# A change to a kernel

A Trainium2 kernel in raw Bass for eight cores. Each change is traced through the code before it is run; then its result is given, and at the end why.

## The inputs

From the reference program:

~~~python
kernel_name = 'mk_prb_d1_jaxref_1024_3732dc'
def setup_inputs(seed: int = 0):
    np.random.seed(seed)
    _w = jnp.asarray
    def _L0_attn_setup():
        import jax, jax.numpy as jnp
        import numpy as np
        B, T, D, H = (4, 2048, 1024, 16)
        HD = D // H
        def l2_norm(x, eps=1e-12):
            return x / jnp.maximum(jnp.linalg.norm(x, axis=-1, keepdims=True), eps)
        key = jax.random.key(seed)
        ks = jax.random.split(key, 11)
        std = 0.02
        w = lambda k, shape: jax.random.normal(k, shape, jnp.float32) * std
        return dict(x=jax.random.normal(ks[0], (B, T, D), jnp.float32), Wq=w(ks[1], (D, D)), Wk=w(ks[2], (D, D)), Wv=w(ks[3], (D, D)), Wgamma=w(ks[4], (D, H)), Wf1=w(ks[5], (D, HD)), Wf2=w(ks[6], (HD, D)), Wog1=w(ks[7], (D, HD)), Wog2=w(ks[8], (HD, D)), norm_w=jnp.ones((D,), jnp.float32), Wo=w(ks[9], (D, D)))
    _L0_attn_in = _L0_attn_setup()
    def _L0_ffn_setup():
        import jax, jax.numpy as jnp
        import numpy as np
        D_IN, D_HID = (1024, 4096)
        def _ternary(key, shape):
            return jax.random.randint(key, shape, -1, 2).astype(jnp.float32)
        def _tlin(x, w, s):
            return jnp.einsum('bsi,oi->bso', x, w) * s
        key = jax.random.key(seed)
        ks = jax.random.split(key, 12)
        inv = lambda fan: 1.0 / np.sqrt(fan).astype(np.float32)
        return {'x': jax.random.normal(ks[0], (4, 2048, D_IN), dtype=jnp.float32), 'w1_w': _ternary(ks[1], (D_HID, D_IN)), 'w1_s': jax.random.uniform(ks[2], (D_HID,), dtype=jnp.float32) * inv(D_IN), 'w2_w': _ternary(ks[3], (D_HID, D_IN)), 'w2_s': jax.random.uniform(ks[4], (D_HID,), dtype=jnp.float32) * inv(D_IN), 'h1_w': _ternary(ks[5], (D_HID, D_HID)), 'h1_s': jax.random.uniform(ks[6], (D_HID,), dtype=jnp.float32) * inv(D_HID), 'h2_w': _ternary(ks[7], (D_HID, D_HID)), 'h2_s': jax.random.uniform(ks[8], (D_HID,), dtype=jnp.float32) * inv(D_HID), 'w3_w': _ternary(ks[9], (D_IN, D_HID)), 'w3_s': jax.random.uniform(ks[10], (D_IN,), dtype=jnp.float32) * inv(D_HID)}
    _L0_ffn_in = _L0_ffn_setup()
    _d = {
        "L0_attn_x": _L0_attn_in["x"],
        "L0_attn_Wq": _L0_attn_in["Wq"],
        "L0_attn_Wk": _L0_attn_in["Wk"],
        "L0_attn_Wv": _L0_attn_in["Wv"],
        "L0_attn_Wgamma": _L0_attn_in["Wgamma"],
        "L0_attn_Wf1": _L0_attn_in["Wf1"],
        "L0_attn_Wf2": _L0_attn_in["Wf2"],
        "L0_attn_Wog1": _L0_attn_in["Wog1"],
        "L0_attn_Wog2": _L0_attn_in["Wog2"],
        "L0_attn_norm_w": _L0_attn_in["norm_w"],
        "L0_attn_Wo": _L0_attn_in["Wo"],
        "L0_ffn_w1_w": _L0_ffn_in["w1_w"],
        "L0_ffn_w1_s": _L0_ffn_in["w1_s"],
        "L0_ffn_w2_w": _L0_ffn_in["w2_w"],
        "L0_ffn_w2_s": _L0_ffn_in["w2_s"],
        "L0_ffn_h1_w": _L0_ffn_in["h1_w"],
        "L0_ffn_h1_s": _L0_ffn_in["h1_s"],
        "L0_ffn_h2_w": _L0_ffn_in["h2_w"],
        "L0_ffn_h2_s": _L0_ffn_in["h2_s"],
        "L0_ffn_w3_w": _L0_ffn_in["w3_w"],
        "L0_ffn_w3_s": _L0_ffn_in["w3_s"],
    }
    _x0 = _d["L0_attn_x"]
    _d["L0_attn_x"] = jax.random.normal(jax.random.fold_in(jax.random.key(seed), 1), (8, 4096, 1024), dtype=_x0.dtype)
    del _x0
    return _d
~~~

## The kernel

This version passes the check below. Parts that the changes do not touch are left out, as marked.

~~~python
import numpy as np
import ml_dtypes
import concourse.bass as bass
import concourse.mybir as mybir
from concourse.bass_utils import run_bass_kernel_spmd
from contextlib import ExitStack
BF16 = mybir.dt.bfloat16
F32 = mybir.dt.float32
AF = mybir.ActivationFunctionType
ALU = mybir.AluOpType
AX = mybir.AxisListType
BND = ml_dtypes.bfloat16
T, D, NH, HD, CH = 4096, 1024, 16, 64, 64
BT = 1024
NB = T // BT
NT = T // 128
SBK = 16
def _tile_ocp(w):
    din, dout = w.shape
    dc, oc = din // 128, dout // 128
    return np.ascontiguousarray(
        w.reshape(dc, 128, oc, 128).transpose(2, 1, 0, 3).reshape(oc, 128, dc * 128))
def host_prepare(inputs):
    g = lambda n: np.ascontiguousarray(np.asarray(inputs[n], dtype=np.float32))
    cm = {}
# ... lines 26 to 32 left out
    for nm, k in (("s1", "L0_ffn_w1_s"), ("s2", "L0_ffn_w2_s"),
                  ("sh1", "L0_ffn_h1_s"), ("sh2", "L0_ffn_h2_s"),
                  ("s3", "L0_ffn_w3_s")):
        cm[nm] = np.ascontiguousarray(g(k).reshape(-1, 128).T)
    by_half = np.arange(1024).reshape(8, 2, 64).transpose(1, 0, 2).reshape(-1)
    for nm, k in (("wq", "L0_attn_Wq"), ("wk", "L0_attn_Wk")):
        cm[nm] = np.ascontiguousarray(g(k).reshape(8, 128, 1024))
# ... lines 40 to 47 left out
    cm["actc"] = np.tile(np.array([[1e-5, 1.0, 4e-5, 0.0]], np.float32), (128, 1))
# ... lines 49 to 51 left out
        np.concatenate([np.concatenate([su, iu], 1)] * 2, 0)).astype(BND)
    lc = np.zeros((128, 128), np.float32)
    lc[0:64, 0:64] = iu
    lc[64:128, 64:128] = iu
    cm["lcum"] = lc.astype(BND)
    cm["ident"] = np.eye(128).astype(BND)
    sel = np.zeros((128, 2), np.float32)
    sel[63, 0] = sel[127, 1] = 1.0
    cm["sel"] = sel.astype(BND)
    cm["lcum2"] = (lc + np.eye(128, dtype=np.float32)).astype(BND)
    xs = [np.ascontiguousarray(np.asarray(inputs["L0_attn_x"][b], np.float32)) for b in range(8)]
    return cm, xs
def declare_io(nc):
    d = {}
    def di(name, shape, dtype, kind="ExternalInput"):
        d[name] = nc.dram_tensor(name, list(shape), dtype, kind=kind).ap()
    di("x", (T, D), F32)
    di("xT", (D, T), F32)
    for nm in ("wq", "wk", "wv"):
        di(nm, (8, 128, 1024), F32)
    di("wgam", (128, 128), F32)
    di("f1og1", (128, 1024), F32)
    di("f2og2", (128, 1024), F32)
    di("w12", (16, 128, 4096), F32)
    di("h1t", (32, 128, 4096), F32)
    di("h2t", (32, 128, 4096), F32)
    di("w3t", (8, 128, 4096), F32)
    di("wot", (8, 128, 1024), F32)
    for nm, n in (("s1", 32), ("s2", 32), ("sh1", 32), ("sh2", 32), ("s3", 8), ("nw", 8)):
        di(nm, (128, n), F32)
    di("actc", (128, 4), F32)
    di("mask", (128, 128), BF16)
    di("lcum", (128, 128), BF16)
    di("ident", (128, 128), BF16)
    di("sel", (128, 2), BF16)
    di("lcum2", (128, 128), BF16)
    di("y", (8, 128, T), F32, kind="ExternalOutput")
    for nm in ("hd1", "hd2", "hd3"):
        di(nm, (32, 128, T), BF16, kind="Internal")
    di("pd", (64, 2, 64, 8, 64), BF16, kind="Internal")
    for nm in ("nd", "ed"):
        di(nm, (64, 16, 64, 64), BF16, kind="Internal")
    di("fmd", (NT, 128, 2048), BF16, kind="Internal")
    di("vd", (64, 2, 64, 512), BF16, kind="Internal")
    di("kd", (64, 2, 64, 512), BF16, kind="Internal")
    di("ond", (8, 128, T), BF16, kind="Internal")
    return d
def unit_places():
    pre, place, tail = list(range(16)), {}, []
    n = 16
    for tk in range(NT):
        b = tk // 8
        cnt = ((1, 1, 0, 1, 1, 1, 1), (1, 1, 1, 1, 1, 1, 2), (1, 1, 1, 1, 1, 1, 2), (1, 1, 0, 1, 1, 1, 1))[b]
        for k in range(7):
            place[tk, k] = list(range(n, n + cnt[k]))
            n += cnt[k]
    tail = list(range(n, 256))
    return pre, place, tail
def build_program():
    nc = bass.Bass("TRN2", target_bir_lowering=False)
    io = declare_io(nc)
    stack = ExitStack()
    PRE, PLACE, TAIL = unit_places()
    def unit_ot(nu):
        u = nu % 64
        return (u // 2, u % 2) if nu >= 4 else (u % 2, u // 2)
    def sem(name):
        return stack.enter_context(nc.semaphore("s_" + name))
    def sem2(name):
        return [sem(name + "0"), sem(name + "1")]
    def sem3(name):
        return [sem(name + "0"), sem(name + "1"), sem(name + "2")]
    def sem4(name):
        return [sem(name + "%d" % i) for i in range(4)]
    def sb(name, shape, dtype, st):
        return st.enter_context(nc.sbuf_tensor(name, shape, dtype))
    with stack:
        lcum = sb("c_lcum", [128, 128], BF16, stack)
        lcum2 = sb("c_lcum2", [128, 128], BF16, stack)
        mask = sb("c_mask", [128, 128], BF16, stack)
        ident = sb("c_ident", [128, 128], BF16, stack)
        sel = sb("c_sel", [128, 2], BF16, stack)
        actc = sb("c_actc", [128, 4], F32, stack)
        s1c = sb("c_s1", [128, 32], F32, stack)
        s2c = sb("c_s2", [128, 32], F32, stack)
        sh1c = sb("c_sh1", [128, 32], F32, stack)
        sh2c = sb("c_sh2", [128, 32], F32, stack)
        s3c = sb("c_s3", [128, 8], F32, stack)
        nwc = sb("c_nw", [128, 8], F32, stack)
# ... lines 141 to 146 left out
        dn01 = stack.enter_context(nc.psum_tensor("dn01", [128, 1024], F32))
        b23 = stack.enter_context(nc.psum_tensor("b23", [128, 1024], F32))
        b45 = stack.enter_context(nc.psum_tensor("b45", [128, 1024], F32))
        b67 = stack.enter_context(nc.psum_tensor("b67", [128, 1024], F32))
# ... lines 151 to 155 left out
            gkb = sb("gkb", [128, 1024], BF16, st)
            em = sb("em", [128, 1024], BF16, st)
            ep = sb("ep", [128, 1024], BF16, st)
            ea = sb("ea", [128, 1024], BF16, st)
            za = sb("za", [128, 1024], F32, st)
# ... lines 161 to 180 left out
        HB = [sb("HB%d" % i, [128, 32 * BT], BF16, stack) for i in range(2)]
        with ExitStack() as st:
            E = sb("E", [128, 4096], F32, st)
            N = sb("N", [128, 4096], BF16, st)
# ... lines 185 to 208 left out
        E_STORES = 8 * SBK
        s_const, s_pw, s_wqkv = sem("const"), sem("pw"), sem3("wqkv")
        s_wl = sem3("wl")
        s_xl, s_bn, s_mv, s_lnr, s_rs, s_xnm, s_xT = (
            sem2("xl"), sem("bn"), sem("mv"), sem("lnr"), sem("rs"), sem("xnm"), sem("xt"))
        s_id, s_xp, s_actc = sem("id"), [sem("xp%d" % i) for i in range(6)], sem("actc")
        s_z, s_zc, s_q, s_qa, s_k, s_ka, s_ksq = (
            sem("z"), sem("zc"), sem("q"), sem("qa"), sem("k"), sem("ka"), sem("ksq"))
        s_ss, s_ssm, s_rl, s_rn, s_kn = sem("ss"), sem("ssm"), sem("rl"), sem("rn"), sem("kn")
        s_gm, s_ga, s_gp, s_v, s_vc, s_vs = (
            sem("gm"), sem("ga"), sem("gp"), sem("v"), sem("vc"), sem2("vs"))
        s_gk, s_abs, s_ez, s_ln1, s_mn, s_gkb = (
            sem("gk"), sem("abs"), sem("ez"), sem("ln1"), sem("mn"), sem("gkb"))
        s_c1, s_c2, s_ep, s_em, s_ea = sem("c1"), sem("c2"), sem("ep"), sem("em"), sem("ea")
        s_kb, s_eg, s_ab, s_pk = sem("kb"), sem("eg"), sem("ab"), sem("pk")
        s_xe, s_pT, s_fk, s_fa, s_fq = sem("xe"), sem("pT"), sem("fk"), sem("fa"), sem("fq")
        s_dm, s_dc, s_ks, s_fs = sem("dm"), sem("dc"), sem2("ks"), sem2("fs")
        s_oT, s_oe = sem("oT"), sem("oe")
        s_ap, s_ape, s_ns = sem("ap"), sem("ape"), sem("ns")
        s_l1a, s_l1b, s_l1t, s_l1h = sem("l1a"), sem("l1b"), sem("l1t"), sem("l1h")
        s_hs, s_hl, s_hm, s_hg = sem2("hs"), sem2("hl"), sem("hm"), sem("hg")
        s_nl, s_inv, s_e16, s_es = sem("nl"), sem("inv"), sem("e16"), sem("es")
        s_rr, s_bi = sem2("rr"), sem("bi")
# ... lines 232 to 239 left out
        def chunk_place(h):
            c, pos = h // 7, h % 7
            return (c, pos) if c < 64 else (None, pos)
        def pe_unit(e, nu, both=True):
            b, u = nu // 64, nu % 64
            oc, ts = unit_ot(nu)
            slot, bk = nu // 4, nu % 2
            r = ring[slot % 3]
            w = (oc % 2) * 2048
            if nu % 4 == 0:
                e.wait_ge(s_wl[slot % 3], SBK * (slot // 3 + 1))
            if nu == 0:
                e.wait_ge(s_xe, 4)
            if nu == 2 or (u == 0 and b):
                e.wait_ge(s_xe, 8 * (b + 1))
            if nu >= 2:
                e.wait_ge(s_l1t, nu - 1)
            for dc in range(8):
                mm = e.matmul(dn01[:, bk * 512:bk * 512 + 512], r[:, w + dc * 128:w + dc * 128 + 128],
                              xn[b % 2][:, dc, ts * 512:ts * 512 + 512], start=(dc == 0), stop=(dc == 7))
            mm.then_inc(s_l1a, 1)
            if not both:
                return
            pe_unit_b(e, nu)
        def pe_unit_b(e, nu):
            b, u = nu // 64, nu % 64
            oc, ts = unit_ot(nu)
            bk = nu % 2
            r = ring[nu // 4 % 3]
            if nu >= 2:
                e.wait_ge(s_l1h, nu - 1)
            w = (oc % 2) * 2048 + 1024
            for dc in range(8):
                mm = e.matmul(b23[:, bk * 512:bk * 512 + 512], r[:, w + dc * 128:w + dc * 128 + 128],
                              xn[b % 2][:, dc, ts * 512:ts * 512 + 512], start=(dc == 0), stop=(dc == 7))
            mm.then_inc(s_l1b, 1)
        def pe_proj(e, tk, kind):
            b, c0 = tk // 8, (tk % 8) * 128
            for hf in range(2):
                for dc in range(8):
                    mm = e.matmul(b45[:, hf * 512:hf * 512 + 512], xn[b % 2][:, dc, c0:c0 + 128],
                                  wqkv[:, kind, dc, hf * 512:hf * 512 + 512], start=(dc == 0), stop=(dc == 7))
            return mm
        def pe_xnt(e, j):
            P = b45 if j >= 8 or j % 2 == 0 else b67
            e.wait_ge(s_xnm, j + 1)
            if 2 <= j < 8:
                e.wait_ge(s_xe, j - 1)
            for dc in range(8):
                mm = e.matmul(P[:, dc * 128:dc * 128 + 128], xnt_of(j)[:, dc * 128:dc * 128 + 128], ident[:],
                              start=True, stop=True)
            mm.then_inc(s_xT, 1)
        def pe_pack(e, tk, kind):
            if kind == 0:
# ... lines 294 to 300 left out
            for p in range(8):
                m = kind * 1024 + p * 128
                mm = e.matmul(b67[:, p * 128:p * 128 + 128], pack[tk % 2][:, m:m + 128], ident[:],
                              start=True, stop=True)
            mm.then_inc(s_pT, 1)
        def pe_dec(e, tk):
            e.wait_ge(s_ep, tk + 1)
            for p in range(8):
                mm = e.matmul(b67[:, 528 + 2 * p:530 + 2 * p], ep[:, p * 128:p * 128 + 128], sel[:],
                              start=True, stop=True, skip_group_check=True)
            mm.then_inc(s_dm, 1)
        def pe_ap(e, tk, half):
            F = fm[tk % 2]
            for pl in range(4):
                p = half * 4 + pl
                for hp in range(2):
                    r0 = hp * 64
                    o0 = hp * 512 + pl * 128
                    for c in range(2):
                        mm = e.matmul(b67[c * 64:c * 64 + 64, o0:o0 + 128], F[r0:r0 + 64, p, c * 64:c * 64 + 64],
                                      F[r0:r0 + 64, 8 + p:24:8, c * 64:c * 64 + 64],
                                      start=True, stop=True, tile_position=(r0, c * 64), skip_group_check=True)
            mm.then_inc(s_ap, 1)
        def tensor_p1(e):
            e.wait_ge(s_id, SBK)
            for j in range(4):
                pe_xnt(e, j)
            for nu in PRE[0:2]:
                pe_unit(e, nu)
            for j in range(4, 8):
                pe_xnt(e, j)
            for nu in PRE[2:]:
                pe_unit(e, nu)
            e.wait_ge(s_const, 10 * SBK)
            for tk in range(NT):
                b, c0 = tk // 8, (tk % 8) * 128
                if tk % 8 == 0:
                    e.wait_ge(s_xe, 8 * (b + 1))
                if tk:
                    e.wait_ge(s_ep, tk)
                    e.wait_ge(s_em, tk)
                else:
                    e.wait_ge(s_wqkv[0], 8 * SBK)
                pe_proj(e, tk, 0).then_inc(s_q, 1)
                if tk:
                    e.wait_ge(s_ea, tk)
                if tk % 4 == 0:
                    if tk == 0:
                        e.wait_ge(s_pw, 3 * SBK)
                    for dc in range(8):
                        mm = e.matmul(b67[:, 0:512], f1og1[:, dc * 128:dc * 128 + 128],
                                      xn[b % 2][:, dc, c0:c0 + 512], start=(dc == 0), stop=(dc == 7))
                    mm.then_inc(s_z, 1)
                for dc in range(8):
                    mm = e.matmul(b67[:, 512:528], xn[b % 2][:, dc, c0:c0 + 128], wgam[:, dc * 16:dc * 16 + 16],
# ... lines 356 to 361 left out
                if tk:
                    e.wait_ge(s_zc, tk // 4 + 1)
                    e.wait_ge(s_ga, tk + 1)
                    e.wait_ge(s_dc, tk)
                    pe_pack(e, tk - 1, 0)
# ... lines 367 to 401 left out
                if tk:
                    e.wait_ge(s_ape, 2 * tk - 1)
                    pe_ap(e, tk - 1, 1)
                for nu in PLACE[tk, 5]:
                    pe_unit(e, nu)
                e.wait_ge(s_gkb, tk + 1)
                if tk + 8 < NT:
                    e.wait_ge(s_xe, tk + 9)
                for hf in range(2):
                    mm = e.matmul(b45[:, hf * 512:hf * 512 + 512], lcum[:], gkb[:, hf * 512:hf * 512 + 512],
                                  start=True, stop=True)
                mm.then_inc(s_c1, 1)
                if tk:
                    e.wait_ge(s_ape, 2 * tk)
                else:
                    e.wait_ge(s_ga, 1)
                for hf in range(2):
                    mm = e.matmul(b67[:, hf * 512:hf * 512 + 512], lcum2[:], gkb[:, hf * 512:hf * 512 + 512],
                                  start=True, stop=True)
                mm.then_inc(s_c2, 1)
                for nu in PLACE[tk, 6]:
                    pe_unit(e, nu)
            for k, nu in enumerate(TAIL):
                pe_unit(e, nu)
                if k == 1:
                    e.wait_ge(s_ea, NT)
                    pe_dec(e, NT - 1)
                if k == 2:
                    e.wait_ge(s_dc, NT)
# ... lines 431 to 438 left out
                if k == 6:
                    e.wait_ge(s_ape, 2 * NT - 1)
                    pe_ap(e, NT - 1, 1)
        def pe_half_group(e, Gd, half):
# ... lines 443 to 460 left out
        def tensor_p2(e):
            for Gd in range(256):
                pe_half_group(e, Gd, 0)
                pe_half_group(e, Gd, 1)
# ... lines 465 to 524 left out
        def pe_ot(e, tk, hf):
            if hf == 0:
                e.wait_ge(s_on, tk + 1)
            if tk or hf:
                e.wait_ge(s_oe, 2 * tk + hf)
            for i in range(4):
                m = hf * 512 + i * 128
                mm = e.matmul(b67[:, 512 + i * 128:640 + i * 128], gt[tk % 2][:, m:m + 128], ident[:],
                              start=True, stop=True, skip_group_check=True)
            mm.then_inc(s_oT, 1)
        def turn_place(h):
            t, q = h // 14 - 1, h % 14
            return (t, q - 4) if 0 <= t < NT and q in (4, 5) else (None, None)
        def tensor_p3(e):
            for h in range(512):
                pe_half_group(e, 256 + h // 2, h % 2)
                c, pos = chunk_place(h)
                if c is not None:
                    pe_chain(e, c, pos)
                tk, hf = turn_place(h)
                if tk is not None:
                    pe_ot(e, tk, hf)
# ... lines 547 to 579 left out
        def xb_of(j):
            return xb[j % 2] if j >= 6 else (xb[0], xb[1], za, mn, ksq, kn)[j]
        def xnt_of(j):
            return xnt[j % 2] if j >= 6 else (xnt[0], xnt[1], em, ep, ea, gkb)[j]
        def dve_ln_stats(e, j):
            x = xb_of(j)
            if j < 8:
                e.wait_ge(s_xp[j % 6], SBK * (j // 6 + 1))
            else:
                e.wait_ge(s_xl[j % 2], SBK * (j // 2 - 3))
            if j:
                e.wait_ge(s_mv, j)
            e.bn_stats(st6[:, 0:6], x[:, 0:512]).then_inc(s_bn, 1)
            e.bn_stats(st6[:, 6:12], x[:, 512:1024]).then_inc(s_bn, 1)
            e.wait_ge(s_bn, 2 * (j + 1))
            if j >= 2:
                e.wait_ge(s_xnm, j - 1)
            e.bn_aggr(mv[:, (j % 2) * 2:(j % 2) * 2 + 2], st6[:]).then_inc(s_mv, 1)
        def dve_ln_norm(e, j):
            e.wait_ge(s_rs, j + 1)
            e.wait_ge(s_mv, j + 1)
            if j >= 6:
                e.wait_ge(s_xT, j - 5 if j < 8 else j - 1)
            e.tensor_scalar(xnt_of(j)[:], xb_of(j)[:], mv[:, (j % 2) * 2:(j % 2) * 2 + 1],
                            rst[:, j % 2:j % 2 + 1], op0=ALU.subtract, op1=ALU.mult).then_inc(s_xnm, 1)
        def dve_unit(e, nu):
            oc, ts = unit_ot(nu)
            bk, O = nu % 2, (nu // 64) * 32 + oc
            e.wait_ge(s_l1b, nu + 1)
            e.wait_ge(s_l1t, nu + 1)
            if ts == 0 and O >= 2:
                e.wait_ge(s_hs[O % 2], SBK * (O // 2))
            e.scalar_tensor_tensor(hst[O % 2][:, ts * 512:ts * 512 + 512], b23[:, bk * 512:bk * 512 + 512],
                                   s2c[:, oc:oc + 1], tsl[bk][:], op0=ALU.mult, op1=ALU.mult).then_inc(s_l1h, 1)
        def dve_ape(e, tk, half):
            n = 2 * tk + half
            e.wait_ge(s_ap, n + 1)
            if half == 0 and tk:
                e.wait_ge(s_ns, 12 * SBK * tk)
            e.tensor_tensor(npt[:, half].rearrange("p a h t -> p h a t"),
                            b67[:].rearrange("p (h a t) -> p h a t", h=8, a=2),
                            mask[:].rearrange("p (a t) -> p a t", a=2).unsqueeze(1).broadcast_to((128, 8, 2, 64)),
                            op=ALU.mult).then_inc(s_ape, 1)
        def dve_fm(e, tk, kind):
            pb = tk % 2
            e.wait_ge(s_pT, 3 * tk + kind + 1)
            if kind == 2 and tk >= 2:
                e.wait_ge(s_fs[pb], SBK * (tk // 2))
            e.tensor_copy(fm[pb][:, kind * 8:kind * 8 + 8, :].rearrange("p a b -> p (a b)"),
                          b67[:]).then_inc(s_fk if kind == 0 else s_fq, 1)
        def vector_p1(e):
            for j in range(9):
                if j < 8:
                    dve_ln_stats(e, j)
                if j:
                    dve_ln_norm(e, j - 1)
            e.wait_ge(s_const, 10 * SBK)
            for nu in PRE[0:2]:
                dve_unit(e, nu)
            dve_ln_stats(e, 8)
            dve_ln_norm(e, 8)
            for nu in PRE[2:]:
                dve_unit(e, nu)
            for tk in range(NT):
                pb, j = tk % 2, tk + 9
                if j < NT:
# ... lines 646 to 648 left out
                if tk:
                    dve_fm(e, tk - 1, 0)
                e.wait_ge(s_ksq, tk + 1)
                if tk:
                    e.wait_ge(s_rl, tk)
                e.reduce_sum(ss[:], h16(ksq[:]), axis=AX.X).then_inc(s_ss, 1)
                e.wait_ge(s_ss, tk + 1)
                e.tensor_scalar(ss[:], ss[:], 1e-24, None, op0=ALU.max).then_inc(s_ssm, 1)
                if PLACE[tk, 2]:
                    for nu in PLACE[tk, 1]:
                        dve_unit(e, nu)
                e.wait_ge(s_ga, tk + 1)
                if tk:
                    e.wait_ge(s_eg, tk)
                e.tensor_scalar(gp[:], tg[:], -0.5, -0.5, op0=ALU.mult, op1=ALU.add).then_inc(s_gp, 1)
                e.wait_ge(s_v, tk + 1)
                if tk >= 2:
                    e.wait_ge(s_vs[pb], 2 * SBK * (tk // 2))
                e.tensor_copy(vb[pb][:], b45[:]).then_inc(s_vc, 1)
                for nu in PLACE[tk, 2] or PLACE[tk, 1]:
                    dve_unit(e, nu)
                if tk:
                    dve_fm(e, tk - 1, 2)
                e.wait_ge(s_abs, tk + 1)
                if tk:
                    e.wait_ge(s_gkb, tk)
                e.tensor_scalar(mn[:], b45[:], 0.0, None, op0=ALU.min).then_inc(s_mn, 1)
                if tk:
                    dve_ape(e, tk - 1, 0)
                e.wait_ge(s_mn, tk + 1)
                e.wait_ge(s_ln1, tk + 1)
                if tk:
                    e.wait_ge(s_c2, tk)
                e.tensor_tensor(gkb[:], mn[:], za[:], op=ALU.subtract).then_inc(s_gkb, 1)
                e.wait_ge(s_rn, tk + 1)
                e.wait_ge(s_ka, tk + 1)
                if tk:
                    e.wait_ge(s_ab, tk)
                e.tensor_tensor(h16(kn[:]), h16(kb[pb][:]), rn[:].unsqueeze(-1).broadcast_to((128, 16, 64)),
                                op=ALU.mult).then_inc(s_kn, 1)
                if j < NT:
                    dve_ln_norm(e, j)
                for nu in PLACE[tk, 3] + PLACE[tk, 4]:
                    dve_unit(e, nu)
                if tk:
                    dve_ape(e, tk - 1, 1)
                for nu in PLACE[tk, 5]:
                    dve_unit(e, nu)
                e.wait_ge(s_em, tk + 1)
                e.wait_ge(s_kn, tk + 1)
                if tk >= 2:
                    e.wait_ge(s_pT, 3 * (tk - 1))
                    e.wait_ge(s_ks[pb], 2 * SBK * (tk // 2))
                e.tensor_tensor(pack[pb][:, 0:1024], kn[:], em[:], op=ALU.mult).then_inc(s_kb, 1)
                e.wait_ge(s_kb, tk + 1)
                e.tensor_copy(kt[pb][:].rearrange("p (h a b) -> p a h b", h=2, a=8),
                              pack[pb][:, 0:1024].rearrange("p (a h b) -> p a h b", h=2, a=8)).then_inc(s_kt, 1)
                e.wait_ge(s_ea, tk + 1)
                e.wait_ge(s_gp, tk + 1)
                e.tensor_tensor(h16(ea[:]), h16(ea[:]), gp[:].unsqueeze(-1).broadcast_to((128, 16, 64)),
                                op=ALU.mult).then_inc(s_eg, 1)
                e.wait_ge(s_ep, tk + 1)
                e.wait_ge(s_qa, tk + 1)
                e.tensor_tensor(pack[pb][:, 2048:3072], qb[pb][:], ep[:], op=ALU.mult).then_inc(s_pk, 1)
                e.wait_ge(s_eg, tk + 1)
                e.tensor_tensor(pack[pb][:, 1024:2048], kn[:], ea[:], op=ALU.mult).then_inc(s_ab, 1)
                for nu in PLACE[tk, 6]:
                    dve_unit(e, nu)
# ... lines 717 to 770 left out
        def dve_gstat(e, tk):
            g = gt[tk % 2]
            e.wait_ge(s_gm2[tk % 2], 4 * SBK * (tk // 2 + 1))
            if tk:
                e.wait_ge(s_gv, tk)
            e.bn_stats(gst[:, 0:6], g[:, 0:512]).then_inc(s_gb, 1)
            e.bn_stats(gst[:, 6:12], g[:, 512:1024]).then_inc(s_gb, 1)
            e.wait_ge(s_gb, 2 * (tk + 1))
            if tk:
                e.wait_ge(s_on, tk)
            e.bn_aggr(gmv[:], gst[:]).then_inc(s_gv, 1)
        def dve_oln(e, tk):
            g = gt[tk % 2]
            e.wait_ge(s_gr, tk + 1)
            e.wait_ge(s_gv, tk + 1)
            e.tensor_scalar(g[:], g[:], gmv[:, 0:1], grs[:, 0:1],
                            op0=ALU.subtract, op1=ALU.mult).then_inc(s_on, 1)
        def vector_p3(e):
            e.wait_ge(s_es, E_STORES)
            e.memset(Sst[:], 0.0).then_inc(s_bi, 1)
            e.wait_ge(s_bi, 1)
            for h in range(452):
                c, pos = chunk_place(h)
                if c is not None:
                    dve_chain(e, c, pos)
                if h == 450:
                    dve_gstat(e, NT - 1)
                if h == 451:
                    dve_oln(e, NT - 1)
        def vector_p4(e):
# ... lines 801 to 805 left out
            for n in range(64):
# ... lines 807 to 812 left out
                e.scalar_tensor_tensor(b, pf[:, ts * 512:ts * 512 + 512], s3c[:, oc:oc + 1], b,
                                       op0=ALU.mult, op1=ALU.add).then_inc(s_y1, 1)
                e.wait_ge(s_y1, n + 1)
                e.wait_ge(s_fW, n + 1)
                e.tensor_tensor(b, b, pw[:, ts * 512:ts * 512 + 512], op=ALU.add).then_inc(s_y, 1)
        def act_rstd(e, j):
            r = rst[:, j % 2:j % 2 + 1]
            e.wait_ge(s_mv, j + 1)
            e.activation(r, mv[:, (j % 2) * 2 + 1:(j % 2) * 2 + 2], AF.Ln, bias=actc[:, 0:1]).then_inc(s_lnr, 1)
            e.wait_ge(s_lnr, j + 1)
            e.activation(r, r, AF.Exp, scale=-0.5).then_inc(s_rs, 1)
        def act_xe(e, j):
            P = b45 if j >= 8 or j % 2 == 0 else b67
            b, c0 = j // 8, (j % 8) * 128
            e.wait_ge(s_xT, j + 1)
            e.copy(xn[b % 2][:, :, c0:c0 + 128], P[:].rearrange("p (a b) -> p a b", a=8)).then_inc(s_xe, 1)
        def act_dec(e, tk):
            e.wait_ge(s_dm, tk + 1)
            e.copy(dec[:, 2 * tk:2 * tk + 2, :].rearrange("q c p -> q p c"),
                   b67[:, 528:544].rearrange("q (p c) -> q p c", c=2)).then_inc(s_dc, 1)
        def act_fa(e, tk):
            pb = tk % 2
            e.wait_ge(s_pT, 3 * tk + 2)
            if tk >= 2:
                e.wait_ge(s_fs[pb], SBK * (tk // 2))
            e.copy(fm[pb][:, 8:16, :].rearrange("p a b -> p (a b)"), b67[:]).then_inc(s_fa, 1)
        def act_unit(e, nu):
            oc, bk = unit_ot(nu)[0], nu % 2
            e.wait_ge(s_l1a, nu + 1)
            if nu >= 2:
                e.wait_ge(s_l1h, nu - 1)
            e.activation(tsl[bk][:], dn01[:, bk * 512:bk * 512 + 512], AF.Silu,
                         scale=s1c[:, oc:oc + 1]).then_inc(s_l1t, 1)
        def act_xload(e, j):
            e.dma_start(out=xb_of(j)[:], in_=io["x"][j * 128:j * 128 + 128, :]).then_inc(s_xp[j % 6], SBK)
        def scalar_p1(e):
# ... lines 849 to 851 left out
                act_xload(e, j)
            e.wait_ge(s_actc, SBK)
            for j in range(8):
                act_rstd(e, j)
                if j in (2, 3):
                    e.wait_ge(s_xnm, j - 1)
                    act_xload(e, j + 4)
                if 0 < j < 5:
                    act_xe(e, j - 1)
            e.wait_ge(s_const, 10 * SBK)
            for nu in PRE[0:2]:
                act_unit(e, nu)
            for j in range(4, 8):
                act_xe(e, j)
            act_rstd(e, 8)
            for nu in PRE[2:]:
                act_unit(e, nu)
            for tk in range(NT):
                pb, j = tk % 2, tk + 9
                e.wait_ge(s_q, tk + 1)
                if tk >= 2:
                    e.wait_ge(s_pk, tk - 1)
                e.activation(qb[pb][:], b45[:], AF.Silu).then_inc(s_qa, 1)
                if tk % 4 == 0:
                    e.wait_ge(s_z, tk // 4 + 1)
                    e.copy(zog[:, tk * 128:tk * 128 + 512], b67[:, 0:512]).then_inc(s_zc, 1)
                e.wait_ge(s_gm, tk + 1)
                if tk:
                    e.wait_ge(s_dm, tk)
                    e.wait_ge(s_gp, tk)
                e.activation(tg[:], b67[:, 512:528], AF.Tanh, scale=0.5).then_inc(s_ga, 1)
                if tk:
                    act_dec(e, tk - 1)
# ... lines 885 to 887 left out
                if tk >= 2:
                    e.wait_ge(s_kn, tk - 1)
                e.activation(kb[pb][:], b45[:], AF.Silu).then_inc(s_ka, 1)
                e.wait_ge(s_ka, tk + 1)
                if tk:
                    e.wait_ge(s_ss, tk)
                e.square(ksq[:], kb[pb][:]).then_inc(s_ksq, 1)
                for nu in PLACE[tk, 1]:
                    act_unit(e, nu)
                if tk:
                    act_fa(e, tk - 1)
                for nu in PLACE[tk, 2]:
                    act_unit(e, nu)
                e.wait_ge(s_gk, tk + 1)
                if tk:
                    e.wait_ge(s_gkb, tk)
                e.activation(za[:], b45[:], AF.Abs).then_inc(s_abs, 1)
                e.wait_ge(s_abs, tk + 1)
                e.activation(za[:], za[:], AF.Exp, scale=-1.0).then_inc(s_ez, 1)
                e.wait_ge(s_ez, tk + 1)
                e.activation(za[:], za[:], AF.Ln, bias=actc[:, 1:2]).then_inc(s_ln1, 1)
                if j < NT:
                    act_rstd(e, j)
                e.wait_ge(s_ssm, tk + 1)
                if tk:
                    e.wait_ge(s_kn, tk)
                e.activation(rn[:], ss[:], AF.Ln).then_inc(s_rl, 1)
                e.wait_ge(s_rl, tk + 1)
                e.activation(rn[:], rn[:], AF.Exp, scale=-0.5).then_inc(s_rn, 1)
                for nu in PLACE[tk, 3]:
                    act_unit(e, nu)
                if tk + 8 < NT:
                    act_xe(e, tk + 8)
                for k in (4, 5):
                    for nu in PLACE[tk, k]:
                        act_unit(e, nu)
                e.wait_ge(s_c1, tk + 1)
                if tk:
                    e.wait_ge(s_pk, tk)
                e.activation(ep[:], b45[:], AF.Exp).then_inc(s_ep, 1)
                if tk:
                    e.wait_ge(s_kb, tk)
                e.activation(em[:], b45[:], AF.Exp, scale=-1.0).then_inc(s_em, 1)
                e.wait_ge(s_c2, tk + 1)
                if tk:
                    e.wait_ge(s_ab, tk)
                e.activation(ea[:], b67[:], AF.Exp).then_inc(s_ea, 1)
                for nu in PLACE[tk, 6]:
                    act_unit(e, nu)
            for k, nu in enumerate(TAIL):
                if k == 0:
                    e.wait_ge(s_v, NT)
                if k < 8:
                    dma_hload(e, 0, 4 * k, 4 * k + 4)
                act_unit(e, nu)
                if k == 1:
# ... lines 944 to 946 left out
        def act_gelu(e, Gd):
            k, G = Gd // 256, Gd % 256
            oc, ts, bk = (G % 64) // 2, G % 2, Gd % 2
            O = 128 + Gd // 2
            e.wait_ge(s_hm, Gd + 1)
            if ts == 0:
                e.wait_ge(s_hs[O % 2], SBK * (O // 2))
            e.activation(hst[O % 2][:, ts * 512:ts * 512 + 512], dn01[:, bk * 512:bk * 512 + 512], AF.Gelu,
                         scale=(sh1c if k == 0 else sh2c)[:, oc:oc + 1]).then_inc(s_hg, 1)
        def act_hstore(e, Gd):
            k, blk, oc, O = 1 + Gd // 256, (Gd % 256) // 64, (Gd % 64) // 2, 128 + Gd // 2
            e.wait_ge(s_hg, Gd + 1)
            e.dma_start(out=hds[k][oc, :, blk * BT:blk * BT + BT], in_=hst[O % 2][:]).then_inc(s_hs[O % 2], SBK)
        def scalar_p2(e):
            for Gd in range(256):
                act_gelu(e, Gd)
                if Gd % 2:
                    act_hstore(e, Gd)
                J, ts = Gd // 2, Gd % 2
                g, q = J // 14, J % 14
                if g < 8 and q in (11, 12):
                    if q == 11 and ts == 0:
                        e.wait_ge(s_inv, 126 * (g + 1))
                    c = ((q - 11) * 2 + ts) * 1024
                    e.copy(N[:, c:c + 1024], E[:, c:c + 1024]).then_inc(s_e16, 1)
        def act_chain(e, c, pos):
            tk, cp = c // 2, c % 2
            if pos == 2:
                e.wait_ge(s_um, c + 1)
                e.copy(Usb[:], b45[:, 0:512]).then_inc(s_U, 1)
                if cp == 0 and tk:
                    act_grs(e, tk - 1)
            if pos == 4:
                e.wait_ge(s_og, c + 1)
                if c:
                    e.wait_ge(s_g, c)
                e.activation(th[:], b45[:, 512:1024], AF.Tanh, scale=0.5).then_inc(s_th, 1)
        def act_oe(e, tk, hf):
            e.wait_ge(s_oT, 2 * tk + hf + 1)
            if hf == 0 and tk:
                e.wait_ge(s_os, SBK * tk)
            e.copy(oT[:, hf * 4:hf * 4 + 4, :].rearrange("p a b -> p (a b)"), b67[:, 512:1024]).then_inc(s_oe, 1)
        def act_grs(e, tk):
            e.wait_ge(s_gv, tk + 1)
            e.activation(grs[:], gmv[:, 1:2], AF.Ln, bias=actc[:, 2:3]).then_inc(s_gl, 1)
            e.wait_ge(s_gl, tk + 1)
            e.activation(grs[:], grs[:], AF.Exp, scale=-0.5).then_inc(s_gr, 1)
# ... lines 994 to 1007 left out
        def slot_free(e, n):
            m = n - 3
            if m < 0:
                return
            if m < 64:
                e.wait_ge(s_l1b, 4 * (m + 1))
            elif m < 320:
                e.wait_ge(s_hm, 2 * (m - 63))
            else:
                e.wait_ge(s_fF, 2 * (m - 319))
        def slot_load(e, n):
            slot_free(e, n)
            if n < 64:
                src = io["w12"][n % 16]
            elif n < 192:
                src = io["h1t"][(n - 64) % 32]
            elif n < 320:
                src = io["h2t"][(n - 192) % 32]
            else:
                src = io["w3t"][(n - 320) % 8]
            e.dma_start(out=ring[n % 3][:], in_=src).then_inc(s_wl[n % 3], SBK)
# ... lines 1029 to 1052 left out
        def sp_hstore(e, O):
            blk, oc = O // 32, O % 32
            e.wait_ge(s_l1h, 2 * (O + 1) if O else 3)
            e.dma_start(out=hds[0][oc, :, blk * BT:blk * BT + BT], in_=hst[O % 2][:]).then_inc(s_hs[O % 2], SBK)
        def dma_hload(e, n, d0, d1):
# ... lines 1058 to 1069 left out
        def sp_units(e, us):
            for nu in us:
                if nu % 2:
                    sp_hstore(e, nu // 2)
        def sp_xload(e, j):
            e.wait_ge(s_xnm, j - 1)
            e.dma_start(out=xb[j % 2][:], in_=io["x"][j * 128:j * 128 + 128, :]).then_inc(s_xl[j % 2], SBK)
        def sp_kd(e, tk):
            pb = tk % 2
            e.wait_ge(s_kt, tk + 1)
            for c in range(2):
                e.dma_start(out=io["kd"][2 * tk + c].rearrange("h s w -> s h w"),
                            in_=kt[pb][c * 64:c * 64 + 64, :].rearrange("p (h w) -> p h w", h=2)).then_inc(s_ks[pb], SBK)
        def sp_fmd(e, tk):
            pb = tk % 2
            e.wait_ge(s_fa, tk + 1)
            e.wait_ge(s_fq, tk + 1)
            e.dma_start(out=io["fmd"][tk], in_=fm[pb][:, 8:24, :].rearrange("p a b -> p (a b)")).then_inc(s_fs[pb], SBK)
        def sp_npt(e, tk):
            e.wait_ge(s_ape, 2 * (tk + 1))
            for c in range(2):
                for hf in range(2):
                    e.dma_start(out=io["pd"][2 * tk + c, :, :, hf * 4:hf * 4 + 4, :].rearrange("h s p t -> s h (p t)"),
                                in_=npt[c * 64:c * 64 + 64, hf, 1].rearrange("s (h p) t -> s h (p t)", h=2)
                                ).then_inc(s_ns, SBK)
                    for hp in range(2):
                        u = hp * 8 + hf * 4
                        e.dma_start(out=io["nd"][2 * tk + c, u:u + 4].rearrange("u s t -> s u t"),
                                    in_=npt[c * 64:c * 64 + 64, hf, 0, hp * 4:hp * 4 + 4, :]).then_inc(s_ns, SBK)
        def sync_p1(e):
            for nm, dst in (("mask", mask), ("lcum", lcum), ("lcum2", lcum2), ("sel", sel), ("nw", nwc),
                            ("s1", s1c), ("s2", s2c), ("sh1", sh1c), ("sh2", sh2c), ("s3", s3c)):
                e.dma_start(out=dst[:], in_=io[nm][:]).then_inc(s_const, SBK)
            sp_xload(e, 8)
            sp_xload(e, 9)
            sp_units(e, PRE)
            for tk in range(NT):
                pb, j = tk % 2, tk + 10
                if j < NT:
                    sp_xload(e, j)
                if tk:
                    sp_kd(e, tk - 1)
                sp_units(e, PLACE[tk, 0])
                sp_units(e, PLACE[tk, 1])
                e.wait_ge(s_vc, tk + 1)
                for c in range(2):
                    e.dma_start(out=io["vd"][2 * tk + c].rearrange("h s w -> s h w"),
                                in_=vb[pb][c * 64:c * 64 + 64, :].rearrange("p (h w) -> p h w", h=2)
                                ).then_inc(s_vs[pb], SBK)
                for k in (2, 3, 4):
                    sp_units(e, PLACE[tk, k])
                if tk:
                    sp_fmd(e, tk - 1)
                    sp_npt(e, tk - 1)
                for k in (5, 6):
                    sp_units(e, PLACE[tk, k])
            for k, nu in enumerate(TAIL):
                if k == 2:
                    sp_kd(e, NT - 1)
                sp_units(e, (nu,))
                if k == 7:
                    sp_fmd(e, NT - 1)
                    sp_npt(e, NT - 1)
                if k == 15:
                    for s, v in ((s_kn, NT), (s_ab, NT), (s_pk, NT), (s_kb, NT), (s_eg, NT), (s_dm, NT),
                                 (s_gkb, NT), (s_c2, NT), (s_ss, NT), (s_ksq, NT), (s_xT, NT), (s_pT, 3 * NT),
                                 (s_vs[0], 32 * SBK), (s_vs[1], 32 * SBK),
                                 (s_ks[0], 32 * SBK), (s_ks[1], 32 * SBK), (s_kt, NT)):
                        e.wait_ge(s, v)
        def sp_nload(e, g):
            if g:
                e.wait_ge(s_es, SBK * g)
            e.dma_start(out=N[:], in_=io["nd"][8 * g:8 * g + 8].rearrange("c u s t -> (c u) (s t)")).then_inc(s_nl, SBK)
        def sp_estore(e, g):
            e.wait_ge(s_e16, 4 * (g + 1))
            e.dma_start(out=io["ed"][8 * g:8 * g + 8].rearrange("c u s t -> (c u) (s t)"), in_=N[:]).then_inc(s_es, SBK)
        def sp_records(e, tk):
# ... lines 1147 to 1150 left out
            for dst, src in ((fmr[tb][:].rearrange("p a b -> p (a b)"), io["fmd"][tk]),
                             (kr[tb][:], io["kd"][c2].rearrange("c h s w -> (h s) c w")),
                             (vr[tb][:], io["vd"][c2].rearrange("c h s w -> (h s) c w")),
                             (pr[tb][:].rearrange("p c a b -> p c (a b)"),
                              io["pd"][c2].rearrange("c h s p t -> (h s) c (p t)"))):
                e.dma_start(out=dst, in_=src).then_inc(s_rr[tb], SBK)
            for c in range(2):
                for hp in range(2):
# ... lines 1159 to 1179 left out
        def sync_p3(e):
            for h in range(512):
# ... lines 1182 to 1187 left out
                J = h // 4
# ... lines 1189 to 1201 left out
        def sp_gmove(e, c):
            tk, cp = c // 2, c % 2
            e.wait_ge(s_g, c + 1)
            if cp == 0 and tk >= 2:
                e.wait_ge(s_oT, 2 * (tk - 1))
            for hp in range(2):
                r0 = 64 - hp * 64
                e.dma_start(out=gt[tk % 2][cp * 64:cp * 64 + 64, hp * 512:hp * 512 + 512],
                            in_=gw[r0:r0 + 64, :]).then_inc(s_gm2[tk % 2], SBK)
        def sp_oln(e, hh, i):
            if hh >= 3:
                e.wait_ge(s_fW, 16 * ((hh - 3) // 2) + 15 + (hh - 3) % 2)
            e.dma_start(out=oln[hh % 3][:, 2 * i:2 * i + 2, :],
                        in_=io["ond"][2 * i:2 * i + 2, :, hh * 512:hh * 512 + 512].rearrange("d f t -> f d t")
                        ).then_inc(s_ol[hh % 3], SBK)
        def sp_fx(e, n):
            m, ts = n // 2, n % 2
            blk, oc = m // 8, m % 8
            if n >= 4:
                e.wait_ge(s_ys[n % 4], SBK * (n // 4))
            t0 = blk * BT + ts * 512
            e.dma_start(out=xy[n % 4], in_=io["xT"][oc * 128:oc * 128 + 128, t0:t0 + 512]).then_inc(s_fx[n % 4], SBK)
# ... lines 1224 to 1246 left out
            def _(e):
                tensor_p1(e)
                tensor_p2(e)
                tensor_p3(e)
                tensor_p4(e)
            @block.vector
            def _(e):
                vector_p1(e)
                vector_p2(e)
                vector_p3(e)
                vector_p4(e)
            @block.scalar
            def _(e):
                scalar_p1(e)
                scalar_p2(e)
                scalar_p3(e)
            @block.gpsimd
            def _(e):
                gpsimd_all(e)
            @block.sync
            def _(e):
                sync_p1(e)
                sync_p2(e)
                sync_p3(e)
                sync_p4(e)
    return nc
def kernel(**inputs):
    cm, xs = host_prepare(inputs)
# ... lines 1275 to 1288 left out
~~~

## The check

Each version is built for the chip and then run in the instruction-level simulator with its race detector on. The run must end, and the outputs must be finite and agree with the reference within bounds. A version can fail by a data race, a semaphore race, a deadlock, NaN or inf, wrong values, a read of memory that it has not written, or a refusal by the build. The simulator fills memory that was never written with NaN and refuses most reads of bytes that still belong to an earlier tile. The race detector takes semaphore waits and drains, with what follows from them, as order. Queue order serves between TensorE's matmuls and transposes, except in the row-tile case below; on another engine it does not order a compute instruction's write after an earlier compute instruction's read, whatever the distance. It also counts as data races, when nothing orders them, two engines on one PSUM bank and 32-partition quadrant, reads included; two matmuls from different row tiles of one tiling mode into one bank and quadrant; and two Pool instructions in which different Q7 cores both read or both write the same 16 partitions, the cores being counted from each operand's start partition. A wait on an engine's compute instruction covers its earlier compute instructions. Most reads of SBUF or PSUM bytes last written under another tensor's name are refused, padding included.

## Change 1, to the kernel above

~~~diff
--- before.py
+++ after.py
@@ -58,7 +58,6 @@
     sel = np.zeros((128, 2), np.float32)
     sel[63, 0] = sel[127, 1] = 1.0
     cm["sel"] = sel.astype(BND)
-    cm["lcum2"] = (lc + np.eye(128, dtype=np.float32)).astype(BND)
     xs = [np.ascontiguousarray(np.asarray(inputs["L0_attn_x"][b], np.float32)) for b in range(8)]
     return cm, xs
 def declare_io(nc):
@@ -84,7 +83,6 @@
     di("lcum", (128, 128), BF16)
     di("ident", (128, 128), BF16)
     di("sel", (128, 2), BF16)
-    di("lcum2", (128, 128), BF16)
     di("y", (8, 128, T), F32, kind="ExternalOutput")
     for nm in ("hd1", "hd2", "hd3"):
         di(nm, (32, 128, T), BF16, kind="Internal")
@@ -127,7 +125,6 @@
         return st.enter_context(nc.sbuf_tensor(name, shape, dtype))
     with stack:
         lcum = sb("c_lcum", [128, 128], BF16, stack)
-        lcum2 = sb("c_lcum2", [128, 128], BF16, stack)
         mask = sb("c_mask", [128, 128], BF16, stack)
         ident = sb("c_ident", [128, 128], BF16, stack)
         sel = sb("c_sel", [128, 2], BF16, stack)
@@ -219,7 +216,7 @@
             sem("gm"), sem("ga"), sem("gp"), sem("v"), sem("vc"), sem2("vs"))
         s_gk, s_abs, s_ez, s_ln1, s_mn, s_gkb = (
             sem("gk"), sem("abs"), sem("ez"), sem("ln1"), sem("mn"), sem("gkb"))
-        s_c1, s_c2, s_ep, s_em, s_ea = sem("c1"), sem("c2"), sem("ep"), sem("em"), sem("ea")
+        s_c1, s_gs, s_ep, s_em, s_ea = sem("c1"), sem("gs"), sem("ep"), sem("em"), sem("ea")
         s_kb, s_eg, s_ab, s_pk = sem("kb"), sem("eg"), sem("ab"), sem("pk")
         s_xe, s_pT, s_fk, s_fa, s_fq = sem("xe"), sem("pT"), sem("fk"), sem("fa"), sem("fq")
         s_dm, s_dc, s_ks, s_fs = sem("dm"), sem("dc"), sem2("ks"), sem2("fs")
@@ -331,7 +328,7 @@
                 pe_xnt(e, j)
             for nu in PRE[2:]:
                 pe_unit(e, nu)
-            e.wait_ge(s_const, 10 * SBK)
+            e.wait_ge(s_const, 9 * SBK)
             for tk in range(NT):
                 b, c0 = tk // 8, (tk % 8) * 128
                 if tk % 8 == 0:
@@ -339,11 +336,12 @@
                 if tk:
                     e.wait_ge(s_ep, tk)
                     e.wait_ge(s_em, tk)
+                    e.wait_ge(s_gs, tk)
                 else:
                     e.wait_ge(s_wqkv[0], 8 * SBK)
                 pe_proj(e, tk, 0).then_inc(s_q, 1)
-                if tk:
-                    e.wait_ge(s_ea, tk)
+                if tk >= 2:
+                    e.wait_ge(s_ape, 2 * (tk - 1))
                 if tk % 4 == 0:
                     if tk == 0:
                         e.wait_ge(s_pw, 3 * SBK)
@@ -411,14 +409,6 @@
                     mm = e.matmul(b45[:, hf * 512:hf * 512 + 512], lcum[:], gkb[:, hf * 512:hf * 512 + 512],
                                   start=True, stop=True)
                 mm.then_inc(s_c1, 1)
-                if tk:
-                    e.wait_ge(s_ape, 2 * tk)
-                else:
-                    e.wait_ge(s_ga, 1)
-                for hf in range(2):
-                    mm = e.matmul(b67[:, hf * 512:hf * 512 + 512], lcum2[:], gkb[:, hf * 512:hf * 512 + 512],
-                                  start=True, stop=True)
-                mm.then_inc(s_c2, 1)
                 for nu in PLACE[tk, 6]:
                     pe_unit(e, nu)
             for k, nu in enumerate(TAIL):
@@ -633,7 +623,7 @@
                     dve_ln_stats(e, j)
                 if j:
                     dve_ln_norm(e, j - 1)
-            e.wait_ge(s_const, 10 * SBK)
+            e.wait_ge(s_const, 9 * SBK)
             for nu in PRE[0:2]:
                 dve_unit(e, nu)
             dve_ln_stats(e, 8)
@@ -678,7 +668,8 @@
                 e.wait_ge(s_mn, tk + 1)
                 e.wait_ge(s_ln1, tk + 1)
                 if tk:
-                    e.wait_ge(s_c2, tk)
+                    e.wait_ge(s_gs, tk)
+                    e.wait_ge(s_c1, tk)
                 e.tensor_tensor(gkb[:], mn[:], za[:], op=ALU.subtract).then_inc(s_gkb, 1)
                 e.wait_ge(s_rn, tk + 1)
                 e.wait_ge(s_ka, tk + 1)
@@ -694,6 +685,9 @@
                     dve_ape(e, tk - 1, 1)
                 for nu in PLACE[tk, 5]:
                     dve_unit(e, nu)
+                e.wait_ge(s_c1, tk + 1)
+                e.wait_ge(s_gkb, tk + 1)
+                e.tensor_tensor(za[:], b45[:], gkb[:], op=ALU.add).then_inc(s_gs, 1)
                 e.wait_ge(s_em, tk + 1)
                 e.wait_ge(s_kn, tk + 1)
                 if tk >= 2:
@@ -858,7 +852,7 @@
                     act_xload(e, j + 4)
                 if 0 < j < 5:
                     act_xe(e, j - 1)
-            e.wait_ge(s_const, 10 * SBK)
+            e.wait_ge(s_const, 9 * SBK)
             for nu in PRE[0:2]:
                 act_unit(e, nu)
             for j in range(4, 8):
@@ -901,6 +895,7 @@
                 e.wait_ge(s_gk, tk + 1)
                 if tk:
                     e.wait_ge(s_gkb, tk)
+                    e.wait_ge(s_ea, tk)
                 e.activation(za[:], b45[:], AF.Abs).then_inc(s_abs, 1)
                 e.wait_ge(s_abs, tk + 1)
                 e.activation(za[:], za[:], AF.Exp, scale=-1.0).then_inc(s_ez, 1)
@@ -928,10 +923,10 @@
                 if tk:
                     e.wait_ge(s_kb, tk)
                 e.activation(em[:], b45[:], AF.Exp, scale=-1.0).then_inc(s_em, 1)
-                e.wait_ge(s_c2, tk + 1)
+                e.wait_ge(s_gs, tk + 1)
                 if tk:
                     e.wait_ge(s_ab, tk)
-                e.activation(ea[:], b67[:], AF.Exp).then_inc(s_ea, 1)
+                e.activation(ea[:], za[:], AF.Exp).then_inc(s_ea, 1)
                 for nu in PLACE[tk, 6]:
                     act_unit(e, nu)
             for k, nu in enumerate(TAIL):
@@ -1097,7 +1092,7 @@
                         e.dma_start(out=io["nd"][2 * tk + c, u:u + 4].rearrange("u s t -> s u t"),
                                     in_=npt[c * 64:c * 64 + 64, hf, 0, hp * 4:hp * 4 + 4, :]).then_inc(s_ns, SBK)
         def sync_p1(e):
-            for nm, dst in (("mask", mask), ("lcum", lcum), ("lcum2", lcum2), ("sel", sel), ("nw", nwc),
+            for nm, dst in (("mask", mask), ("lcum", lcum), ("sel", sel), ("nw", nwc),
                             ("s1", s1c), ("s2", s2c), ("sh1", sh1c), ("sh2", sh2c), ("s3", s3c)):
                 e.dma_start(out=dst[:], in_=io[nm][:]).then_inc(s_const, SBK)
             sp_xload(e, 8)
@@ -1132,7 +1127,7 @@
                     sp_npt(e, NT - 1)
                 if k == 15:
                     for s, v in ((s_kn, NT), (s_ab, NT), (s_pk, NT), (s_kb, NT), (s_eg, NT), (s_dm, NT),
-                                 (s_gkb, NT), (s_c2, NT), (s_ss, NT), (s_ksq, NT), (s_xT, NT), (s_pT, 3 * NT),
+                                 (s_gkb, NT), (s_c1, NT), (s_gs, NT), (s_ss, NT), (s_ksq, NT), (s_xT, NT), (s_pT, 3 * NT),
                                  (s_vs[0], 32 * SBK), (s_vs[1], 32 * SBK),
                                  (s_ks[0], 32 * SBK), (s_ks[1], 32 * SBK), (s_kt, NT)):
                         e.wait_ge(s, v)
~~~

### Trace

1. The diff, hunk by hunk.
- `host_prepare`, `declare_io`, SBUF: `lcum2` leaves the host constants, the DRAM inputs and the tiles.
- Semaphores: `s_c2` goes and `s_gs` comes.
- The three `s_const` waits go from `10 * SBK` to `9 * SBK`.
- `tensor_p1`, top of trip: a new wait `s_gs >= tk`. The wait `s_ea >= tk` before the first b67 writes becomes `s_ape >= 2 * (tk - 1)` for tk >= 2.
- `tensor_p1`, end of trip: the two `lcum2` matmuls into b67 go, with their `s_ape`/`s_ga` waits.
- `vector_p1`: the `gkb` write waits on `s_gs` and `s_c1` instead of `s_c2`. A new `tensor_tensor` writes `za` from b45 and `gkb`.
- `scalar_p1`: the Abs into `za` also waits on `s_ea >= tk`. `ea` is now Exp of `za` after `s_gs`.
- `sync_p1`: the load list loses `lcum2`. The final wait list has `s_c1` and `s_gs` in place of `s_c2`.

2. Constants. Is 9 the right count? The list is now mask, lcum, sel, nw, s1, s2, sh1, sh2, s3, which makes nine DMAs of 16, so `9 * SBK` = 144 is the full sum. A use is released only once all nine have landed. Whether an unprinted line of `kernel` still names `lcum2` cannot be seen, and nothing is assumed about it.

3. Values. The old host line made `lcum2` equal to `lc + I`, so c2 was the cumulative sum of gkb plus gkb itself. The new line `e.tensor_tensor(za[:], b45[:], gkb[:], op=ALU.add)` adds gkb to the cumulative sum that `lcum` left in b45. The two agree up to fp32 rounding. The operands are one PSUM fp32 [128, 1024] and one SBUF bf16, with the output in SBUF fp32. The Trainium skill's PSUM page allows a VectorE instruction at most one PSUM tensor input, and there is one here.

4. `za` as a reused buffer. At trip tk ACT writes it three times (Abs, Exp, Ln), then DVE reads it in `gkb = mn - za` after `s_ln1 >= tk + 1`. The new write follows `e.wait_ge(s_gkb, tk + 1)`, so that read has finished. ACT reads it for `ea` after `s_gs >= tk + 1`. The next Abs, at trip tk+1, waits `s_ea >= tk + 1` with its own index, so both the DVE write and the ACT read lie before it. At tk = 0 Abs has no such wait. Earlier `za` served as `xb_of(2)`, and its read in `dve_ln_norm(e, 2)` precedes the transpose signals that lead to the projections. This closes.

5. `gkb` as a reused buffer. It is read by the c1 matmul and by the new add. Before the next write DVE waits `s_gs >= tk` and `s_c1 >= tk`, so both reads of trip tk-1 are covered. For tk = 1 both values are 1 and both signals come from trip 0.

6. b67 without the c2 matmul. What last read it before the z/gamma matmuls of trip tk? In trip tk-1 it is `dve_ape(tk - 2, 1)`, which brings `s_ape` to 2(tk-2)+2 = 2(tk-1). That is exactly the new wait: 2 at tk = 2, 62 at tk = 32 and 2·30 = 60 at tk = 31. (The figure 62 has no trip, since the last tk is 31; 60 is the last.) At tk = 1 there is no ape yet. The b67 readers of trip 0 were ACT's zog copy and tanh, which stand before `ep` in ACT's stream. PE has waited `s_ep >= 1`, and a wait on an engine's compute instruction covers its earlier compute instructions. So the b67 reuse is ordered. The gamma and dec lines between are partly unprinted.

7. Deadlock. At trip tk PE posts `s_c1` after `s_gkb >= tk + 1` and `s_xe`. DVE's new add waits on `s_c1 >= tk + 1` after finishing the PLACE 5 units, and PE's PLACE 5 matmuls come before c1. ACT's `ep` and `em` need `s_c1`, `s_pk >= tk` and `s_kb >= tk`, all from the earlier trip. ACT's `ea` needs `s_gs`, which DVE posts without waiting on `ep` or `em`. DVE then waits on `s_em`. The next trip's `pe_proj` needs `s_ep`, `s_em` and `s_gs` at tk. No cycle arises in trips 0, 1 or 31. The tail's `s_ea >= NT` also follows from `s_gs = NT`.

8. b45 between c1 and the next projection. Three reads occur in trip tk: ACT's `e.activation(ep[:], b45[:], AF.Exp)`, ACT's `em` from b45, and the new DVE add. The next write, `pe_proj(e, tk, 0)` of the next trip, waits on all three signals, so write-after-read is covered. Are the reads ordered against each other, given that the check counts two engines in one bank and quadrant, reads included?

9. The first trip by hand, tk = 0. PE posts `s_c1 = 1`. On DVE the waits before the add are `s_c1 >= 1` and `s_gkb >= 1`; the second was met by DVE's own write before PE could start c1. So the add is released by c1 alone. On ACT, `e.wait_ge(s_c1, 1)` is followed at once by `ep` over all of b45, since the `s_pk` wait is skipped at tk = 0, and then by `em` with `s_kb` skipped too. Both engines read the same two banks, [128, 1024] fp32, in all four quadrants.

10. Does any other path order them? From ACT to DVE it would need `s_ep` or `s_em` waited on before the add. DVE's `e.wait_ge(s_em, tk + 1)` stands just after the add, and `s_ep` comes later still. From DVE to ACT it would need `s_gs` before `ep`; ACT's `e.wait_ge(s_gs, tk + 1)` stands after `em`. The earlier ACT waits of that trip (`s_ssm`, PLACE units) precede the add and say nothing of it. At a middle trip, tk = 15, the extra ACT waits are `s_pk >= 15` and `s_kb >= 15`, both from trip 14, so they give no order either. At tk = 31 it is the same.

11. The old code had this pair apart: DVE did not touch b45 after `mn`, and `ea` read b67 on ACT alone. The skill's PSUM page says that ScalarE-read with VectorE-read on one bank and quadrant raises `PSUM_COLLISION`, so the overlap is not harmless because both are reads.

12. The neighbouring b45 pair in the same trip, Abs on ACT and `min` on DVE, is kept apart by `e.wait_ge(s_abs, tk + 1)` before the min. The new add has no such counterpart.

13. Weighing. The constants, values, reuse of `za`, `gkb` and b67, and progress all close. The unordered ACT and DVE reads of b45 occur on the first trip of the token loop and on every later one, released by the same semaphore value. The forecast is a data race reported as a PSUM bank conflict between `ep`/`em` and the new add at tk = 0.

Verdict before the run: it fails with a data race (chance of passing: 4 in 100).

### Result

The version failed with a data race.

~~~text
PsumBankConflict: PSUM bank conflict (core 0): DVE READ(b45) and the earlier Activation READ(b45) both use PSUM bank 4, partitions 0-31, and nothing orders them: the earlier instruction is Activation instruction #72 and engine DVE is only synchronized with Activation instructions through #70.
Prior Instruction I-41952 : ACT Activation out=[dt.bfloat16@em_set:[[1024, 128], [1, 1024]]] in=[dt.float32@b45_set:[[1024, 128], [1, 1024]], 0, -1, 0] func=ActivationFunctionType.Exp  update:S[s_em]++1
Current Instruction I-35820 : DVE TensorTensor out=[dt.float32@za_set:[[1024, 128], [1, 1024]]] in=[dt.float32@b45_set:[[1024, 128], [1, 1024]], dt.bfloat16@gkb_set:[[1024, 128], [1, 1024]]] op=AluOpType.add  update:S[s_gs]++1
~~~

## Why change 1 failed

Another version passed the same check. Against the failing version:

~~~diff
--- before.py
+++ after.py
@@ -687,6 +687,8 @@
                     dve_unit(e, nu)
                 e.wait_ge(s_c1, tk + 1)
                 e.wait_ge(s_gkb, tk + 1)
+                e.wait_ge(s_em, tk + 1)
+                e.wait_ge(s_ep, tk + 1)
                 e.tensor_tensor(za[:], b45[:], gkb[:], op=ALU.add).then_inc(s_gs, 1)
                 e.wait_ge(s_em, tk + 1)
                 e.wait_ge(s_kn, tk + 1)
~~~

The added `e.tensor_tensor(za[:], b45[:], gkb[:], op=ALU.add)` makes DVE read b45, which ACT's `ep` and `em` Exps also read. In each trip DVE's add is released by `s_c1 >= tk + 1` (its `s_gkb` wait is DVE's own), and `ep` starts from the same `s_c1`. `em` follows it and waits, from the second trip, only on `s_kb >= tk` of the earlier trip. DVE's old `e.wait_ge(s_em, tk + 1)` stands after the add, and ACT's `s_gs` wait stands after `em`. Nothing orders the two reads. The message names exactly this pair: the `s_em` read as instruction #72, with DVE synchronized through #70. `ep` is likely unordered too. The trip is likely the first.

In the kernel before the change DVE read nothing of b45 at this place, and `ea` came from b67.

The deciding rule is in the check and in the Trainium skill's PSUM page: two engines on one bank and quadrant conflict, reads included. The repair's `s_em` wait before the add removes it; the `s_ep` wait adds nothing, since `em` follows `ep` and a wait on an engine's compute instruction covers its earlier compute instructions. This is a real cure: neither Exp waits on the add. The page measures ScalarE-read with VectorE-read raising an error and wrong data, so a chip would be harmed where they overlap (not run).

The trace in hindsight. One clause is false: step 7 says that `s_c1`, with `s_pk` and `s_kb`, comes from the earlier trip, but ACT waits for `s_c1 >= tk + 1`, which PE posts in the same trip, as step 9 has it. The finding of no cycle stands, since PE posts it without waiting on `ep`, `em` or the add of that trip. Step 9 decided it: the add and `ep` are both released by `s_c1`, and step 10 showed that DVE's `s_em` wait stands after the add and ACT's `s_gs` wait after `em`. The message names `em`, one of the two reads given in step 13, and its #70 against #72 agrees with step 10. The trip is not printed in the message, so "at tk = 0" stays likely. Step 2's doubt about an unprinted mention of `lcum2` is settled: the repaired version, which drops `lcum2` in the same way, passed the check. Step 6 leaned on partly left-out gamma and dec lines; the passing version, which keeps that `s_ape` wait, supports its finding.

To carry over. When a vector operation newly reads a PSUM tile that ScalarE also reads, look for a wait between the two reads themselves; sharing the producing matmul's semaphore does not order them, and read against read conflicts in one bank and quadrant.
